# A change to a kernel

A Trainium2 kernel in Tile. Each change is traced through the code before it is run; then its result is given, and at the end why.

## The inputs

The reference program's inputs, by name, type and shape:

~~~text
x: float32 [4, 1024, 256]
ctx_1024: float32 [4, 154, 256]
L0_attn_norm_w: float32 [256]
L0_attn_in_proj_w: float32 [256, 1024]
L0_attn_A_proj_w: float32 [512, 512]
L0_attn_A_proj_b: float32 [512]
L0_attn_A_base: float32 [16]
L0_attn_B_proj_w: float32 [512, 16]
L0_attn_C_proj_w: float32 [512, 16]
L0_attn_D: float32 [512]
L0_attn_out_proj_w: float32 [512, 256]
L0_xattn_Wq: float32 [256, 256]
L0_xattn_bq: float32 [256]
L0_xattn_Wk: float32 [256, 256]
L0_xattn_bk: float32 [256]
L0_xattn_Wv: float32 [256, 256]
L0_xattn_bv: float32 [256]
L0_xattn_Wo: float32 [256, 256]
L0_xattn_bo: float32 [256]
L0_ffn_ln1_g: float32 [256]
L0_ffn_ln1_b: float32 [256]
L0_ffn_ln2_g: float32 [256]
L0_ffn_ln2_b: float32 [256]
L0_ffn_Wq: float32 [256, 256]
L0_ffn_bq: float32 [256]
L0_ffn_Wk: float32 [256, 256]
L0_ffn_bk: float32 [256]
L0_ffn_Wv: float32 [256, 256]
L0_ffn_bv: float32 [256]
L0_ffn_Wo: float32 [256, 256]
L0_ffn_bo: float32 [256]
L0_ffn_Wr: float32 [256, 8]
L0_ffn_br: float32 [8]
L0_ffn_e_w1: float32 [8, 256, 1024]
L0_ffn_e_b1: float32 [8, 1024]
L0_ffn_e_w2: float32 [8, 1024, 256]
L0_ffn_e_b2: float32 [8, 256]
~~~

## The kernel

This version passes the check below. Parts that the changes do not touch are left out, as marked.

~~~python
from contextlib import ExitStack
import concourse.bass as bass
import concourse.tile as tile
from concourse import mybir
from concourse._compat import with_exitstack
from concourse.masks import make_causal_mask, make_identity
F32 = mybir.dt.float32
BF16 = mybir.dt.bfloat16
AF = mybir.ActivationFunctionType
ALU = mybir.AluOpType
AX = mybir.AxisListType
PSUM = bass.MemoryType.PSUM
P = 128
B, T, D = 4, 1024, 256
NT = B * T // P
TB = T // P
DIN, NS = 512, 16
S = 154
# ... lines 19 to 24 stand in the diff
MASK = -1e30
BLK = 512
NJ = BLK // P
NTOK = B * T
XW = 260
TOPK = 2
MB = 256
MJ = MB // P
NB = (TOPK * NTOK + E * (MB - 1)) // MB
NOWHERE = float(1 << 24)
BIG = float(1 << 20)
I32 = mybir.dt.int32
@with_exitstack
def decoder_layer(ctx: ExitStack, tc: tile.TileContext, out: bass.AP, a: dict):
    nc = tc.nc
    xf = a["x"].rearrange("b (t p) d -> p (b t) d", p=P)
    of = out.rearrange("b (t p) d -> p (b t) d", p=P)
    const = ctx.enter_context(tc.tile_pool(name="const", bufs=1))
    small = ctx.enter_context(tc.tile_pool(name="small", bufs=2))
    xs = const.tile([P, NT, D], F32, name="xs")
    for b in range(B):
        nc.sync.dma_start(out=xs[:, b * TB : (b + 1) * TB, :], in_=xf[:, b * TB : (b + 1) * TB, :])
    ident = const.tile([P, P], F32, name="ident")
# ... lines 48 to 61 stand in the diff
    nc.vector.memset(eps_rms, EPS_RMS)
    one16 = const.tile([P, 1], F32, name="one16")
    nc.vector.tensor_reduce(one16, ident[:, HD::HP], AX.X, ALU.add)
    below = const.tile([P, P], BF16, name="below")
    nc.gpsimd.memset(below, 1.0)
    nc.gpsimd.affine_select(
        out=below, in_=below, compare_op=ALU.is_ge, fill=0.0, base=-1, pattern=[[1, P]], channel_multiplier=-1
    )
    ones = const.tile([P, P], BF16, name="ones")
    nc.vector.memset(ones, 1.0)
    tok_i = const.tile([P, NT], I32, name="tok_i")
    nc.gpsimd.iota(tok_i, pattern=[[P, NT]], base=0, channel_multiplier=1)
    tok = const.tile([P, NT], F32, name="tok")
    nc.vector.tensor_copy(tok, tok_i)
    first_i = const.tile([P, E], I32, name="first_i")
    nc.gpsimd.iota(first_i, pattern=[[NTOK, E]], base=0, channel_multiplier=0)
    free = const.tile([P, E], F32, name="free")
    nc.vector.tensor_copy(free, first_i)
    slot0 = const.tile([P, E], F32, name="slot0")
    nc.vector.tensor_copy(slot0, first_i)
    dram = ctx.enter_context(tc.tile_pool(name="dram", bufs=1, space=bass.MemoryType.DRAM))
    routed = dram.tile([E * NTOK, XW], F32, name="routed")
    plain = dram.tile([NTOK, D], F32, name="plain")
    parts = dram.tile([TOPK * NTOK, D], F32, name="parts")
    b1s = dram.tile([E, P, FF // P], F32, name="b1s")
    with tc.tile_pool(name="fill", bufs=1) as fp:
        rows = 16
        zero = fp.tile([P, rows, XW], F32, name="zero")
        nc.gpsimd.memset(zero, 0.0)
        nc.gpsimd.memset(zero[:, :, D : D + 1], NOWHERE)
        per = E * NTOK // P
        rv = routed.rearrange("(p r) w -> p r w", p=P)
        for r0 in range(0, per, rows):
            nc.gpsimd.dma_start(out=rv[:, r0 : r0 + rows, :], in_=zero)
        eb1 = fp.tile([P, E, FF // P], F32, name="eb1")
# ... lines 97 to 100 left out
        nc.scalar.activation(out_, var, AF.Sqrt, bias=eps)
# ... lines 102 to 109 left out
    def norm(dst, src, n, tag):
        mv = stats(src, n, tag)
        r = small.tile([P, n], F32, tag=f"r_{tag}", name=f"r_{tag}")
        rstd(r, mv[:, :, 1], eps_ln)
        for j in range(n):
            nc.vector.tensor_scalar(
                dst[:, j, :], src[:, j, :], mv[:, j, 0:1], r[:, j : j + 1], ALU.subtract, ALU.mult
            )
    with ExitStack() as ss:
        wp = ss.enter_context(tc.tile_pool(name="s_w", bufs=1))
        pp = ss.enter_context(tc.tile_pool(name="s_prep", bufs=2))
        sp = ss.enter_context(tc.tile_pool(name="s_scan", bufs=2))
        ps_p = ss.enter_context(tc.tile_pool(name="s_psp", bufs=4, space=PSUM))
        dp = ss.enter_context(tc.tile_pool(name="s_dram", bufs=2, space=bass.MemoryType.DRAM))
# ... lines 124 to 140 left out
        def prepare(blk):
            xb = xs[:, blk * NJ : (blk + 1) * NJ, :]
# ... lines 143 to 153 left out
            for k in range(2):
                tp = ps_p.tile([P, BLK], F32, tag="pp", name="tp")
# ... lines 156 to 171 left out
            rows = dp.tile([2, NS, BLK], F32, tag="rows", name="rows")
# ... lines 173 to 181 left out
        for blk in range(nblk):
            xin, sz, am, rows = ready
# ... lines 184 to 186 left out
            for n in range(NS):
                bcb = sp.tile([P, 2, BLK], F32, tag="bcb", name="bcb", bufs=3)
                nc.sync.dma_start(out=bcb, in_=rows[:, n, :].partition_broadcast(P))
# ... lines 190 to 192 left out
                nc.vector.tensor_mul(db, xin, bcb[:, 0:1, :].to_broadcast([P, 4, BLK]))
                h = sp.tile([P, 4, BLK], F32, tag="h", name="h")
                for c in range(4):
                    nc.vector.tensor_tensor_scan(
                        h[:, c, :], da[:, c, :], db[:, c, :],
                        0.0 if first else carry[:, n, c : c + 1], ALU.mult, ALU.add,
# ... lines 199 to 201 left out
                nc.gpsimd.tensor_mul(h, h, bcb[:, 1:2, :].to_broadcast([P, 4, BLK]))
                for c in range(4):
                    nc.tensor.matmul(ys[c], ident, h[:, c, :], start=n == 0, stop=n == NS - 1)
                if n == NS // 2 and blk + 1 < nblk:
                    ready = prepare(blk + 1)
            for c in range(4):
                nc.vector.scalar_tensor_tensor(xin[:, c, :], xin[:, c, :], d_s[:, c : c + 1], ys[c], ALU.mult, ALU.add)
                nc.vector.tensor_mul(xin[:, c, :], xin[:, c, :], sz[:, c, :])
            for j in range(NJ):
                ps = ps_p.tile([P, BLK], F32, tag="pp", name="ps_o")
                for c in range(4):
                    nc.tensor.matmul(ps[:, :D], xin[:, c, j * P : (j + 1) * P], w_o[:, c, :], start=c == 0, stop=c == 3)
                nc.vector.tensor_add(xs[:, blk * NJ + j, :], xs[:, blk * NJ + j, :], ps[:, :D])
    top = ctx.enter_context(tc.tile_pool(name="top", bufs=1))
    gate = top.tile([P, NT, E], F32, name="gate")
    gsel = top.tile([P, NT, TOPK], F32, name="gsel")
    nsel = top.tile([P, NT], F32, name="nsel")
    g2 = top.tile([P, 2], F32, name="ln2_g")
# ... lines 220 to 391 stand in the diff
            wload(n, [P, 2], a[f"L0_ffn_{n}"].rearrange("(k p) -> p k", p=P)) for n in ("ln1_g", "ln1_b")
        )
# ... lines 394 to 527 stand in the diff
            ps = ps_1.tile([P, n], F32, tag="ps1", name="ps1")
            for k in range(2):
                nc.tensor.matmul(ps, w1[:, k, f * P : (f + 1) * P], hT[:, k, :], start=k == 0, stop=k == 1)
            nc.scalar.activation(mid[:, f, :], ps, AF.Gelu, bias=bias[:, f : f + 1])
        return mid
    def second(ps, mid, w2, j):
        for f in range(FF // P):
            nc.tensor.matmul(ps, mid[:, f, j * P : (j + 1) * P], w2[:, f, :], start=f == 0, stop=f == FF // P - 1)
    with ExitStack() as ss:
        rp = ss.enter_context(tc.tile_pool(name="r_tab", bufs=1))
        most = rp.tile([P, 1], F32, name="most")
        nc.vector.tensor_reduce(most, nsel, AX.X, ALU.max)
        extra = rp.tile([P, 1], BF16, name="extra")
        nc.vector.tensor_scalar(extra, most, float(TOPK), None, ALU.is_gt)
        info = rp.tile([P, 1], F32, name="info")
        with tc.tile_pool(name="r_ps", bufs=1, space=PSUM) as rps:
            ps = rps.tile([P, 1], F32, name="n_extra")
            nc.tensor.matmul(ps, ones, extra, start=True, stop=True)
            nc.vector.tensor_copy(info, ps)
        flag = rp.tile([P, 1], I32, name="flag")
        nc.vector.tensor_copy(flag, info)
        cnt = rp.tile([P, E], F32, name="cnt")
        nc.vector.tensor_sub(cnt, free, slot0)
        step_i = rp.tile([P, NTOK // MB], I32, name="step_i")
        nc.gpsimd.iota(step_i, pattern=[[MB, NTOK // MB]], base=0, channel_multiplier=0)
        step = rp.tile([P, 1, NTOK // MB], F32, name="step")
        nc.vector.tensor_copy(step[:, 0, :], step_i)
        begun = rp.tile([P, E, NTOK // MB], F32, name="begun")
        nc.vector.tensor_tensor(
            begun, cnt.unsqueeze(2).to_broadcast([P, E, NTOK // MB]), step.to_broadcast([P, E, NTOK // MB]), ALU.is_gt
        )
        nc.vector.tensor_reduce(cnt, begun, AX.X, ALU.add)
# ... lines 560 to 564 left out
        nc.gpsimd.iota(num_i, pattern=[[1, NB]], base=0, channel_multiplier=0)
# ... lines 566 to 583 left out
        many = nc.values_load(flag[0:1, 0:1], min_val=0, max_val=P)
        with tc.If(many == 0) as branch:
            with ExitStack() as sb:
                wp = sb.enter_context(tc.tile_pool(name="e_w", bufs=2))
                mp = sb.enter_context(tc.tile_pool(name="e_mid", bufs=2))
# ... lines 589 to 591 left out
                def results(mid, w2, to):
                    y = mp.tile([P, MJ, D], F32, tag="y", name="y")
                    for j in range(MJ):
# ... lines 595 to 597 left out
                        scatter(
                            nc.gpsimd.indirect_dma_start(
                                out=parts, out_offset=bass.IndirectOffsetOnAxis(ap=to[:, j : j + 1], axis=0),
                                in_=y[:, j, :], in_offset=None,
                                bounds_check=TOPK * NTOK - 1, oob_is_err=False,
# ... lines 603 to 605 left out
                before = None
                sb.enter_context(tc.manual_schedule(engines={mybir.EngineType.SP}))
                for n in range(NB):
                    e = nc.sync.value_load(tab[0:1, 0, n : n + 1], min_val=0, max_val=E - 1)
                    s0 = nc.sync.value_load(tab[0:1, 1, n : n + 1], min_val=0, max_val=E * NTOK - MB)
# ... lines 611 to 616 left out
                    bias = wp.tile([P, FF // P], F32, tag="bias", name="bias")
                    nc.sync.dma_start(out=bias, in_=b1s[bass.ds(e, 1)].rearrange("e p f -> p (e f)"))
                    to = mp.tile([P, MJ], I32, tag="to", name="to")
                    nc.vector.tensor_copy(to, xr[:, :, D])
                    hT = mp.tile([P, 2, MB], F32, tag="hT", name="hT")
                    for k in range(2):
                        ps = ps_t.tile([P, MB], F32, tag="tp", name="tp")
# ... lines 624 to 629 left out
                    before = (mid, w2, to)
# ... lines 631 to 642 left out
        with branch.Else():
            with ExitStack() as sb:
                wp = sb.enter_context(tc.tile_pool(name="d_w", bufs=1))
                mp = sb.enter_context(tc.tile_pool(name="d_mid", bufs=2))
# ... lines 647 to 659 left out
                for e in range(E):
# ... lines 661 to 664 left out
                    bias = wp.tile([P, FF // P], F32, tag="bias", name="bias")
# ... lines 666 to 676 left out
_OUT = ((B, T, D), "float32")
# ... lines 678 to 687 left out
    shape, dtype = _OUT
# ... lines 689 to 693 left out
~~~

## The check

Each version is built for the chip and then run in the instruction-level simulator with its race detector on. The run must end, and the outputs must be finite and agree with the reference within bounds. A version can fail by a data race, a semaphore race, a deadlock, NaN or inf, wrong values, a read of memory that it has not written, or a refusal by the build. The simulator fills memory that was never written with NaN and refuses most reads of bytes that still belong to an earlier tile. Tile gives a tile its slot at its first write; tiles of one tag take their slots in the order in which the code first writes them, while other ready work may be reordered; a deadlock over slots is found when the kernel is built.

## Change 1, to the kernel above

~~~diff
--- before.py
+++ after.py
@@ -19,6 +19,8 @@
 SK = S // 2
 H, HD = 16, 16
 HP = 32
+HV = HD + 1
+WV = (H - 1) * HV + HP
 NCH = H * HP // P
 E, FF = 8, 1024
 EPS_LN, EPS_RMS = 1e-5, 1e-6
@@ -48,14 +50,8 @@
     make_identity(nc, ident)
     identb = const.tile([P, P], BF16, name="identb")
     nc.vector.tensor_copy(identb, ident)
-    mask_qk = const.tile([P, P], BF16, name="mask_qk")
+    mask_qk = const.tile([P, P], F32, name="mask_qk")
     make_causal_mask(nc, mask_qk, mask_val=MASK)
-    mask_kq = const.tile([P, P], BF16, name="mask_kq")
-    nc.gpsimd.memset(mask_kq, 0.0)
-    nc.gpsimd.affine_select(
-        out=mask_kq, in_=mask_kq, compare_op=ALU.is_ge, fill=MASK, base=0,
-        pattern=[[1, P]], channel_multiplier=-1,
-    )
     eps_ln = const.tile([P, 1], F32, name="eps_ln")
     nc.vector.memset(eps_ln, EPS_LN)
     eps_rms = const.tile([P, 1], F32, name="eps_rms")
@@ -220,172 +216,213 @@
     nc.sync.dma_start(out=g2, in_=a["L0_ffn_ln2_g"].rearrange("(k p) -> p k", p=P))
     b2 = top.tile([P, 2], F32, name="ln2_b")
     nc.sync.dma_start(out=b2, in_=a["L0_ffn_ln2_b"].rearrange("(k p) -> p k", p=P))
-    mpad = [top.tile([P, 4, HP], F32, name=f"mpad{i}") for i in range(4)]
-    for m in mpad:
-        nc.vector.memset(m, 0.0)
-    turn = [0]
     scattered = {}
     def scatter(dma, to):
         for x in scattered.setdefault(to, []):
             tc.declare_no_dep(dma.ins, x, reason="rows of their own")
         scattered[to].append(dma.ins.name)
     with ExitStack() as ss:
+        cp = ss.enter_context(tc.tile_pool(name="a_const", bufs=1))
         ap_ = ss.enter_context(tc.tile_pool(name="a_work", bufs=2))
-        ps_s = ss.enter_context(tc.tile_pool(name="a_pss", bufs=2, space=PSUM))
-        ps_o = ss.enter_context(tc.tile_pool(name="a_pso", bufs=2, space=PSUM))
-        ps_m = ss.enter_context(tc.tile_pool(name="a_psm", bufs=2, space=PSUM))
+        ps_s = ss.enter_context(tc.tile_pool(name="a_pss", bufs=3, space=PSUM))
+        ps_o = ss.enter_context(tc.tile_pool(name="a_pso", bufs=1, space=PSUM))
+        ps_m = ss.enter_context(tc.tile_pool(name="a_psm", bufs=1, space=PSUM))
         def mm_tile(name):
             return ps_m.tile([P, BLK], F32, tag="mm", name=name)
-        def heads(v):
-            return v.rearrange("p (h i) -> p h i", i=HP)[:, :, :HD]
+        def heads(v, i):
+            return v[:, : H * i].rearrange("p (h i) -> p h i", i=i)[:, :, :HD]
+        mpads = [cp.tile([P, NJ, 4, HP], F32, name=f"mpad{i}") for i in range(2)]
+        for m in mpads:
+            nc.gpsimd.memset(m, 0.0)
+        vss = [cp.tile([P, TB, WV], F32, name=f"vs{i}") for i in range(2)]
+        for v in vss:
+            nc.gpsimd.memset(v, 1.0)
+        turns = {"m": 0, "v": 0}
+        def turn(which, of_):
+            turns[which] += 1
+            return of_[turns[which] % len(of_)]
+        def early(shape, name):
+            return ap_.tile(shape, F32, tag="early", name=name, bufs=2)
+        def late(shape, name):
+            return ap_.tile(shape, F32, tag="late", name=name, bufs=3)
+        def lazy(pool, shape, name):
+            got = []
+            def get():
+                if not got:
+                    got.append(pool(shape, name))
+                return got[0]
+            return get
         class Weights:
-            def __init__(self, pool, name):
+            def __init__(self, name):
                 def padded(n):
-                    raw = pool.tile([P, 2, D], F32, tag="raw", name=f"{name}_raw_{n}", bufs=2)
+                    w = cp.tile([P, 2, H * HP], F32, tag=n, name=f"{name}_{n}")
+                    nc.gpsimd.memset(w, 0.0)
+                    raw = early([P, 2, D], f"{name}_raw_{n}")
                     nc.sync.dma_start(out=raw, in_=a[f"{name}_{n}"].rearrange("(k p) n -> p k n", p=P))
-                    w = pool.tile([P, 2, H * HP], F32, name=f"{name}_{n}")
-                    nc.gpsimd.memset(w, 0.0)
                     for k in range(2):
-                        nc.gpsimd.tensor_copy(heads(w[:, k, :]), raw[:, k, :].rearrange("p (h i) -> p h i", i=HD))
+                        nc.gpsimd.tensor_copy(heads(w[:, k, :], HP), raw[:, k, :].rearrange("p (h i) -> p h i", i=HD))
                     return w
                 def column_padded(n):
-                    v = pool.tile([P, NCH], F32, name=f"{name}_{n}")
+                    v = cp.tile([P, NCH], F32, tag=n, name=f"{name}_{n}")
                     nc.vector.memset(v, 0.0)
                     src = a[f"{name}_{n}"].rearrange("(c g i) -> g i c", g=4, i=HD)
                     for g in range(4):
                         nc.sync.dma_start(out=v[g * HP : g * HP + HD, :], in_=src[g])
                     return v
-                self.q, self.k, self.v = padded("Wq"), padded("Wk"), padded("Wv")
+                def square(n):
+                    w = cp.tile([P, 2, D], F32, tag=n, name=f"{name}_{n}")
+                    nc.sync.dma_start(out=w, in_=a[f"{name}_{n}"].rearrange("(k p) n -> p k n", p=P))
+                    return w
+                def row(n):
+                    w = cp.tile([P, D], F32, tag=n, name=f"{name}_{n}")
+                    nc.sync.dma_start(out=w, in_=a[f"{name}_{n}"].partition_broadcast(P))
+                    return w
+                self.q, self.k = padded("Wq"), padded("Wk")
                 self.bq, self.bk = column_padded("bq"), column_padded("bk")
                 nc.vector.tensor_scalar(self.bk, self.bk, one16, None, ALU.add)
-                raw = pool.tile([P, D], F32, name=f"{name}_bv_raw")
-                nc.sync.dma_start(out=raw, in_=a[f"{name}_bv"].partition_broadcast(P))
-                self.bv = pool.tile([P, H * HP], F32, name=f"{name}_bv")
-                nc.vector.memset(self.bv, 0.0)
-                nc.vector.memset(self.bv.rearrange("p (h i) -> p h i", i=HP)[:, :, HD : HD + 1], 1.0)
-                nc.vector.tensor_copy(heads(self.bv), raw.rearrange("p (h i) -> p h i", i=HD))
-                self.o = pool.tile([P, 2, D], F32, name=f"{name}_Wo")
-                nc.sync.dma_start(out=self.o, in_=a[f"{name}_Wo"].rearrange("(k p) n -> p k n", p=P))
-                self.bo = pool.tile([P, D], F32, name=f"{name}_bo")
-                nc.sync.dma_start(out=self.bo, in_=a[f"{name}_bo"].partition_broadcast(P))
-        def transposed(dst, src, n, scale=None, bias=None):
+                self.v, self.bv, self.o, self.bo = square("Wv"), row("bv"), square("Wo"), row("bo")
+        def transposed(dst, src, n, k, scale=None, bias=None):
+            ps = mm_tile("tp")
+            for j in range(n):
+                nc.tensor.transpose(ps[:, j * P : (j + 1) * P], src[:, j, k * P : (k + 1) * P], ident)
+            if scale is None:
+                nc.vector.tensor_copy(dst[:, k, :], ps[:, : n * P])
+            else:
+                nc.vector.tensor_scalar(
+                    dst[:, k, :], ps[:, : n * P], scale[:, k : k + 1], bias[:, k : k + 1], ALU.mult, ALU.add
+                )
+        def project(dst, w, b, xT, c):
+            n = xT.shape[2]
+            ps = mm_tile("proj")
             for k in range(2):
-                ps = mm_tile("tp")
-                for j in range(n):
-                    nc.tensor.transpose(ps[:, j * P : (j + 1) * P], src[:, j, k * P : (k + 1) * P], ident)
-                if scale is None:
-                    nc.vector.tensor_copy(dst[:, k, :], ps[:, : n * P])
-                else:
-                    nc.vector.tensor_scalar(
-                        dst[:, k, :], ps[:, : n * P], scale[:, k : k + 1], bias[:, k : k + 1], ALU.mult, ALU.add
-                    )
-        def project(dst, w, b, xT):
-            n = xT.shape[2]
-            for c in range(NCH):
-                ps = mm_tile("proj")
-                for k in range(2):
-                    nc.tensor.matmul(ps[:, :n], w[:, k, c * P : (c + 1) * P], xT[:, k, :], start=k == 0, stop=k == 1)
-                nc.scalar.activation(dst[:, c, :], ps[:, :n], AF.Identity, bias=b[:, c : c + 1])
+                nc.tensor.matmul(ps[:, :n], w[:, k, c * P : (c + 1) * P], xT[:, k, :], start=k == 0, stop=k == 1)
+            nc.scalar.activation(dst, ps[:, :n], AF.Identity, bias=b[:, c : c + 1])
         def values(dst, w, xT):
             n = xT.shape[2]
             ps = mm_tile("vals")
             for k in range(2):
-                nc.tensor.matmul(ps[:n, :], xT[:, k, :], w.v[:, k, :], start=k == 0, stop=k == 1)
-            nc.vector.tensor_add(dst, ps[:n, :], w.bv[:n, :])
-        def attend(w, qT, kT, vs, keys, diag):
-            for c in range(NCH):
+                nc.tensor.matmul(ps[:n, :D], xT[:, k, :], w.v[:, k, :], start=k == 0, stop=k == 1)
+            nc.vector.tensor_add(
+                heads(dst, HV), ps[:n, :D].rearrange("p (h i) -> p h i", i=HD),
+                w.bv[:n, :].rearrange("p (h i) -> p h i", i=HD),
+            )
+        def largest(qT, kT, c, keys, diag):
+            m = turn("m", mpads)
+            n_all = [sum(x for _, x in keys) if diag is None else (diag + j + 1) * P for j in range(NJ)]
+            jobs = []
+            twice = small.tile([P, NJ, 4], F32, tag="twice", name="twice") if max(n_all) > BLK else None
+            def few(j0, pair):
+                n = n_all[j0]
+                ps = ps_s.tile([P, 2, BLK], F32, tag="sc", name="ps_max")
+                for j in range(j0, j0 + 2):
+                    for i in range(2):
+                        r = slice((2 * pair + i) * HP, (2 * pair + i + 1) * HP)
+                        nc.tensor.matmul(
+                            ps[:, i, (j - j0) * n : (j - j0 + 1) * n], qT[r, j * P : (j + 1) * P], kT[r, c, :n],
+                            start=True, stop=True,
+                        )
+                nc.vector.tensor_reduce(
+                    m[:, j0 : j0 + 2, 2 * pair : 2 * pair + 2, HD].rearrange("p j i -> p i j"),
+                    ps[:, :, : 2 * n].rearrange("p i (j n) -> p i j n", n=n), AX.X, ALU.max, negate=True,
+                )
+            def many(j, s0, pair):
+                n = n_all[j]
+                s1 = min(n, s0 + BLK)
+                ps = ps_s.tile([P, 2, BLK], F32, tag="sc", name="ps_max")
+                for i in range(2):
+                    r = slice((2 * pair + i) * HP, (2 * pair + i + 1) * HP)
+                    nc.tensor.matmul(
+                        ps[:, i, : s1 - s0], qT[r, j * P : (j + 1) * P], kT[r, c, s0:s1], start=True, stop=True
+                    )
+                if s1 == n:
+                    x = ps[:, :, s1 - s0 - P : s1 - s0]
+                    nc.vector.tensor_add(x, x, mask_qk.unsqueeze(1).to_broadcast([P, 2, P]))
+                to = twice[:, j, 2 * pair : 2 * pair + 2] if s0 else m[:, j, 2 * pair : 2 * pair + 2, HD]
+                nc.vector.tensor_reduce(to, ps[:, :, : s1 - s0], AX.X, ALU.max, negate=True)
+            def put():
+                if twice is not None:
+                    nc.vector.tensor_tensor(m[:, :, :, HD], m[:, :, :, HD], twice, ALU.min)
+                tp = mm_tile("shift")
                 for j in range(NJ):
-                    m = mpad[turn[0] % len(mpad)]
-                    turn[0] += 1
-                    q = slice(j * P, (j + 1) * P)
-                    n = sum(x for _, x in keys) if diag is None else (diag + j + 1) * P
-                    g = 0
-                    while g < 4:
-                        per = 2 if n <= BLK else 1
-                        ps = ps_s.tile([P, 2, BLK], F32, tag="sc", name="ps_max")
-                        for i in range(per):
-                            r = slice((g + i) * HP, (g + i + 1) * HP)
-                            for s0 in range(0, n, BLK):
-                                s1 = min(n, s0 + BLK)
-                                at = i + s0 // BLK
-                                cut = diag is not None and s1 == n
-                                nc.tensor.matmul(
-                                    ps[:, at, : s1 - s0], qT[r, c, q], kT[r, c, s0:s1], start=True, stop=not cut
-                                )
-                                if cut:
-                                    nc.tensor.matmul(
-                                        ps[:, at, s1 - s0 - P : s1 - s0], identb, mask_qk, start=False, stop=True
-                                    )
-                        if per == 2:
-                            nc.vector.tensor_reduce(m[:, g : g + 2, HD], ps[:, :, :n], AX.X, ALU.max, negate=True)
-                        else:
-                            nc.vector.tensor_reduce(
-                                m[:, g, HD : HD + 1], ps.rearrange("p i n -> p (i n)")[:, :n], AX.X, ALU.max, negate=True
-                            )
-                        g += per
-                    tp = mm_tile("shift")
-                    nc.tensor.transpose(tp[:, :P], m.rearrange("p g i -> p (g i)"), ident)
-                    nc.vector.tensor_add(qT[:, c, q], qT[:, c, q], tp[:, :P])
-            oT = ap_.tile([P, NCH, BLK], F32, tag="oT", name="oT", bufs=1)
+                    nc.tensor.transpose(tp[:, j * P : (j + 1) * P], m[:, j].rearrange("p g i -> p (g i)"), ident)
+                nc.vector.tensor_add(qT, qT, tp)
+            if diag is None:
+                for j0 in range(0, NJ, 2):
+                    for pair in (1, 0):
+                        jobs.append(lambda j0=j0, pair=pair: few(j0, pair))
+            else:
+                for j in reversed(range(NJ)):
+                    for s0 in range(0, n_all[j], BLK):
+                        for pair in (1, 0):
+                            jobs.append(lambda j=j, s0=s0, pair=pair: many(j, s0, pair))
+            jobs.append(put)
+            return jobs
+        def weighing(qT, kT, vs, c, keys, diag, oT):
+            used = [x for x in range(len(keys)) if diag is None or x < diag + NJ]
             waiting = []
+            o = []
+            jobs = []
             def weigh():
-                o, c, kt, n, off, pair, pt, end = waiting.pop(0)
+                kt, n, off, pts = waiting.pop(0)
+                if not o:
+                    o.append(ps_o.tile([P, BLK], F32, tag="o", name="ps_o"))
+                for g in range(4):
+                    nc.tensor.matmul(
+                        o[0][g * HP : (g + 1) * HP, off:],
+                        vs[:n, kt, (4 * c + g) * HV : (4 * c + g) * HV + HP],
+                        pts[g // 2][:n, g % 2, off:], start=kt == 0, stop=kt == used[-1],
+                    )
+                if kt == used[-1]:
+                    nc.vector.tensor_copy(oT[c], o[0])
+            def logits(kt, pair):
+                k0, n = keys[kt]
+                off = 0 if diag is None else max(0, kt - diag) * P
+                cut = diag is not None and kt >= diag
+                if pair == 0:
+                    if len(waiting) > 1:
+                        weigh()
+                    waiting.append((kt, n, off, []))
+                ps = ps_s.tile([P, 2, BLK], F32, tag="sc", name="ps_exp")
                 for i in range(2):
-                    g = 2 * pair + i
-                    nc.tensor.matmul(
-                        o[g * HP : (g + 1) * HP, off:],
-                        vs[:n, kt, (4 * c + g) * HP : (4 * c + g + 1) * HP],
-                        pt[:n, i, off:], start=kt == 0, stop=kt == end,
+                    r = slice((2 * pair + i) * HP, (2 * pair + i + 1) * HP)
+                    nc.tensor.matmul(ps[:n, i, off:], kT[r, c, k0 : k0 + n], qT[r, off:], start=True, stop=True)
+                pt = ap_.tile([P, 2, BLK], F32, tag="pt", name="pt", bufs=6)
+                nc.scalar.activation(pt[:n, :, off:], ps[:n, :, off:], AF.Exp, scale=HD**-0.5)
+                if cut:
+                    x = pt[:n, :, off : off + P]
+                    nc.gpsimd.affine_select(
+                        out=x, in_=x, compare_op=ALU.is_ge, fill=0.0, base=0,
+                        pattern=[[0, 2], [1, P]], channel_multiplier=-1,
                     )
-                if kt == end and pair == 1:
-                    nc.vector.tensor_copy(oT[:, c, :], o)
-            for c in range(NCH):
-                o = ps_o.tile([P, BLK], F32, tag="o", name="ps_o")
-                used = [x for x in range(len(keys)) if diag is None or x < diag + NJ]
-                for kt in used:
-                    k0, n = keys[kt]
-                    off = 0 if diag is None else max(0, kt - diag) * P
-                    cut = diag is not None and kt >= diag
-                    for pair in range(2):
-                        ps = ps_s.tile([P, 2, BLK], F32, tag="sc", name="ps_exp")
-                        for i in range(2):
-                            g = 2 * pair + i
-                            r = slice(g * HP, (g + 1) * HP)
-                            nc.tensor.matmul(
-                                ps[:n, i, off:], kT[r, c, k0 : k0 + n], qT[r, c, off:], start=True, stop=not cut
-                            )
-                            if cut:
-                                nc.tensor.matmul(ps[:n, i, off : off + P], identb, mask_kq, start=False, stop=True)
-                        pt = ap_.tile([P, 2, BLK], F32, tag="pt", name="pt", bufs=4)
-                        nc.scalar.activation(pt[:n, :, off:], ps[:n, :, off:], AF.Exp, scale=HD**-0.5)
-                        waiting.append((o, c, kt, n, off, pair, pt, used[-1]))
-                        if len(waiting) > 2:
-                            weigh()
-            while waiting:
-                weigh()
-            res = ap_.tile([P, 2, BLK], F32, tag="res", name="res")
-            on = ap_.tile([P, NJ, D], F32, tag="on", name="on", bufs=1)
-            for j in range(NJ):
+                waiting[-1][3].append(pt)
+            for kt in used:
+                for pair in range(2):
+                    jobs.append(lambda kt=kt, pair=pair: logits(kt, pair))
+            def rest():
+                while waiting:
+                    weigh()
+            jobs.append(rest)
+            return jobs
+        def joined(oT, res):
+            on = lazy(late, [P, NJ, D], "on")
+            def back(j):
                 tp = mm_tile("back")
                 for c in range(NCH):
-                    nc.tensor.transpose(tp[:, c * P : (c + 1) * P], oT[:, c, j * P : (j + 1) * P], ident)
+                    nc.tensor.transpose(tp[:, c * P : (c + 1) * P], oT[c][:, j * P : (j + 1) * P], ident)
                 th = tp.rearrange("p (h i) -> p h i", i=HP)
                 rec = small.tile([P, H, 1], F32, tag="rec", name="rec")
                 nc.vector.reciprocal(rec, th[:, :, HD : HD + 1])
                 nc.vector.tensor_mul(
-                    on[:, j, :].rearrange("p (h i) -> p h i", i=HD), th[:, :, :HD], rec.to_broadcast([P, H, HD])
+                    on()[:, j, :].rearrange("p (h i) -> p h i", i=HD), th[:, :, :HD], rec.to_broadcast([P, H, HD])
                 )
-            transposed(res, on, NJ)
-            return res
+            return [lambda j=j: back(j) for j in range(NJ)] + [lambda k=k: transposed(res(), on(), NJ, k) for k in range(2)]
         def output(w, res, j):
             ps = mm_tile("wo")
             for k in range(2):
                 nc.tensor.matmul(ps[:, :D], res[:, k, j * P : (j + 1) * P], w.o[:, k, :], start=k == 0, stop=k == 1)
             return ps[:, :D]
-        fwp = ss.enter_context(tc.tile_pool(name="f_w", bufs=1))
-        fw = Weights(fwp, "L0_ffn")
         def wload(name, shape, src):
-            t = fwp.tile(shape, F32, name=name)
+            t = cp.tile(shape, F32, name=name)
             nc.sync.dma_start(out=t, in_=src)
             return t
         g1, b1 = (
@@ -394,134 +431,211 @@
         wr = wload("Wr", [P, 2, E], a["L0_ffn_Wr"].rearrange("(k p) e -> p k e", p=P))
         br = wload("br", [P, E], a["L0_ffn_br"].partition_broadcast(P))
         eb2 = wload("e_b2", [E, D], a["L0_ffn_e_b2"])
-        with tc.tile_pool(name="x_w", bufs=1) as wp, tc.tile_pool(name="x_work", bufs=2) as xp:
-            w = Weights(wp, "L0_xattn")
-            for b in range(B):
-                cx = xp.tile([SK, 2, D], F32, tag="cx", name="cx")
-                nc.sync.dma_start(out=cx, in_=a["ctx_1024"][b].rearrange("(c p) d -> p c d", p=SK))
-                cxT = xp.tile([P, 2, S], F32, tag="cxT", name="cxT")
+        held = {}
+        class Group:
+            def __init__(self):
+                self.before, self.units = [], []
+        def context(b):
+            grp = Group()
+            cxT = lazy(early, [P, 2, S], "cxT")
+            kT = ap_.tile([P, NCH, T], F32, tag="kT", name="kT")
+            vs = turn("v", vss)
+            cx = lazy(early, [SK, 2, D], "cx")
+            do = grp.before.append
+            if b == 0:
+                do(lambda: held.update(x=Weights("L0_xattn")))
+            def load():
+                nc.sync.dma_start(out=cx(), in_=a["ctx_1024"][b].rearrange("(c p) d -> p c d", p=SK))
+            def turned(k):
+                ps = mm_tile("cxT")
+                for i in range(2):
+                    nc.tensor.transpose(ps[:, i * SK : (i + 1) * SK], cx()[:, i, k * P : (k + 1) * P], ident[:SK, :SK])
+                nc.vector.tensor_copy(cxT()[:, k, :], ps[:, :S])
+            do(load)
+            for k in range(2):
+                do(lambda k=k: turned(k))
+            for c in range(NCH):
+                do(lambda c=c: project(kT[:, c, :S], held["x"].k, held["x"].bk, cxT(), c))
+            for i in range(2):
+                do(lambda i=i: values(vs[:SK, i, :], held["x"], cxT()[:, :, i * SK : (i + 1) * SK]))
+            for half in range(T // BLK):
+                blk = b * (T // BLK) + half
+                xb = xs[:, blk * NJ : (blk + 1) * NJ, :]
+                u = lazy(early, [P, NJ, D], "u")
+                uT = lazy(early, [P, 2, BLK], "uT")
+                qTs = [ap_.tile([P, BLK], F32, tag="qT", name="qT", bufs=12) for _ in range(NCH)]
+                oT = [ap_.tile([P, BLK], F32, tag="oT", name="oT", bufs=5) for _ in range(NCH)]
+                res = lazy(late, [P, 2, BLK], "res")
+                do(lambda u=u, xb=xb: norm(u(), xb, NJ, "x"))
                 for k in range(2):
-                    ps = mm_tile("cxT")
-                    for i in range(2):
-                        nc.tensor.transpose(ps[:, i * SK : (i + 1) * SK], cx[:, i, k * P : (k + 1) * P], ident[:SK, :SK])
-                    nc.vector.tensor_copy(cxT[:, k, :], ps[:, :S])
-                kT = xp.tile([P, NCH, S], F32, tag="kT", name="kT")
-                project(kT, w.k, w.bk, cxT)
-                vs = xp.tile([SK, 2, H * HP], F32, tag="vs", name="vs")
-                for i in range(2):
-                    values(vs[:, i, :], w, cxT[:, :, i * SK : (i + 1) * SK])
-                for blk in range(b * T // BLK, (b + 1) * T // BLK):
-                    xb = xs[:, blk * NJ : (blk + 1) * NJ, :]
-                    u = xp.tile([P, NJ, D], F32, tag="u", name="u", bufs=1)
-                    norm(u, xb, NJ, "x")
-                    uT = xp.tile([P, 2, BLK], F32, tag="uT", name="uT")
-                    transposed(uT, u, NJ)
-                    qT = xp.tile([P, NCH, BLK], F32, tag="qT", name="qT")
-                    project(qT, w.q, w.bq, uT)
-                    nc.gpsimd.tensor_add(xb, xb, w.bo.unsqueeze(1).to_broadcast([P, NJ, D]))
-                    res = attend(w, qT, kT, vs, [(0, SK), (SK, SK)], None)
+                    do(lambda u=u, uT=uT, k=k: transposed(uT(), u(), NJ, k))
+                for c in range(NCH):
+                    do(lambda uT=uT, q=qTs[c], c=c: project(q, held["x"].q, held["x"].bq, uT(), c))
+                do(lambda xb=xb: nc.gpsimd.tensor_add(xb, xb, held["x"].bo.unsqueeze(1).to_broadcast([P, NJ, D])))
+                def add(j, xb=xb, res=res):
+                    nc.vector.tensor_add(xb[:, j, :], xb[:, j, :], output(held["x"], res(), j))
+                after = joined(oT, res) + [lambda j=j, add=add: add(j) for j in range(NJ)]
+                keys = [(0, SK), (SK, SK)]
+                for c in range(NCH):
+                    grp.units.append((
+                        largest(qTs[c], kT, c, keys, None), weighing(qTs[c], kT, vs, c, keys, None, oT),
+                        after if c == NCH - 1 else [],
+                    ))
+            return grp
+        def route(blk, xb, vb):
+            tl = slice(blk * NJ, (blk + 1) * NJ)
+            us = [lazy(late, [P, NJ, XW], f"row{i}") for i in range(TOPK)]
+            hb = lazy(late, [P, 2, BLK], "hb")
+            sel = small.tile([P, NJ, E], BF16, tag="sel", name="sel")
+            jobs = []
+            def rows():
+                u = us[0]()
+                norm(u[:, :, :D], vb, NJ, "h2")
+                nc.sync.dma_start(out=plain.rearrange("(n p) d -> p n d", p=P)[:, tl, :], in_=u[:, :, :D])
+                nc.gpsimd.tensor_copy(us[1]()[:, :, :D], u[:, :, :D])
+                for i in range(TOPK):
+                    nc.gpsimd.memset(us[i]()[:, :, D:], 0.0)
+                    nc.gpsimd.tensor_scalar(us[i]()[:, :, D], tok[:, tl], float(i * NTOK), None, ALU.add)
+            def choose(j):
+                ps = mm_tile("router")
+                for k in range(2):
+                    nc.tensor.matmul(ps[:, :E], hb()[:, k, j * P : (j + 1) * P], wr[:, k, :], start=k == 0, stop=k == 1)
+                lg = small.tile([P, E], F32, tag="lg", name="lg")
+                nc.vector.tensor_add(lg, ps[:, :E], br)
+                best = small.tile([P, E], F32, tag="best", name="best")
+                nc.vector.max(best, lg)
+                low = small.tile([P, 1], F32, tag="low", name="low")
+                nc.vector.tensor_scalar_mul(low, best[:, 0:1], -1.0)
+                ex = small.tile([P, E], F32, tag="ex", name="ex")
+                nc.scalar.activation(ex, lg, AF.Exp, bias=low)
+                kept = small.tile([P, E], F32, tag="kept", name="kept")
+                nc.vector.scalar_tensor_tensor(kept, lg, best[:, 1:2], ex, ALU.is_ge, ALU.mult)
+                nc.vector.tensor_scalar(sel[:, j, :], lg, best[:, 1:2], None, ALU.is_ge)
+                total = small.tile([P, 1], F32, tag="total", name="total")
+                nc.vector.tensor_reduce(total, kept, AX.X, ALU.add)
+                nc.vector.reciprocal(total, total)
+                gt = gate[:, blk * NJ + j, :]
+                nc.vector.tensor_scalar(gt, kept, total, None, ALU.mult)
+                tp = mm_tile("gateT")
+                nc.tensor.transpose(tp[:E, :P], gt, ident)
+                gT = small.tile([E, P], F32, tag="gT", name="gT")
+                nc.vector.tensor_copy(gT, tp[:E, :P])
+                ps = mm_tile("bias2")
+                nc.tensor.matmul(ps[:, :D], gT, eb2, start=True, stop=True)
+                nc.vector.tensor_add(xb[:, j, :], xb[:, j, :], ps[:, :D])
+            def places():
+                ps = mm_tile("ranks")
+                nc.tensor.matmul(ps[:, : NJ * E], below, sel.rearrange("p j e -> p (j e)"), start=True, stop=True)
+                nc.tensor.matmul(
+                    ps[:, NJ * E : 2 * NJ * E], ones, sel.rearrange("p j e -> p (j e)"), start=True, stop=True
+                )
+                slot = small.tile([P, NJ, E], F32, tag="slot", name="slot")
+                for j in range(NJ):
+                    nc.vector.tensor_add(slot[:, j, :], ps[:, j * E : (j + 1) * E], free)
+                    nc.vector.tensor_add(free, free, ps[:, (NJ + j) * E : (NJ + j + 1) * E])
+                nc.vector.tensor_reduce(nsel[:, tl], sel, AX.X, ALU.add)
+                off = small.tile([P, NJ, E], F32, tag="off", name="off")
+                nc.vector.tensor_scalar(off, sel, -BIG, BIG, ALU.mult, ALU.add)
+                for i in range(TOPK):
+                    at = small.tile([P, NJ, E], F32, tag=f"at{i}", name=f"at{i}")
+                    nc.vector.tensor_tensor(at, slot, off, (ALU.add, ALU.subtract)[i])
+                    place = small.tile([P, NJ], F32, tag=f"place{i}", name=f"place{i}")
+                    nc.vector.tensor_reduce(place, at, AX.X, (ALU.min, ALU.max)[i])
                     for j in range(NJ):
-                        nc.vector.tensor_add(xb[:, j, :], xb[:, j, :], output(w, res, j))
-        with tc.tile_pool(name="f_work", bufs=1) as fp:
-            w = fw
-            for b in range(B):
-                v = fp.tile([P, TB, D], F32, tag="v", name="v")
-                norm(v, xs[:, b * TB : (b + 1) * TB, :], TB, "v")
-                kT = fp.tile([P, NCH, T], F32, tag="kT", name="kT")
-                vs = fp.tile([P, TB, H * HP], F32, tag="vs", name="vs")
-                qTs = []
-                for half in range(T // BLK):
-                    vb = v[:, half * NJ : (half + 1) * NJ, :]
-                    u = fp.tile([P, NJ, D], F32, tag="u", name="u")
-                    norm(u, vb, NJ, "h")
-                    hT = fp.tile([P, 2, BLK], F32, tag="hT", name="hT")
-                    transposed(hT, u, NJ, g1, b1)
-                    qT = fp.tile([P, NCH, BLK], F32, tag="qT", name="qT", bufs=2)
-                    project(qT, w.q, w.bq, hT)
-                    qTs.append(qT)
-                    project(kT[:, :, half * BLK : (half + 1) * BLK], w.k, w.bk, hT)
+                        nc.vector.scalar_tensor_tensor(
+                            at[:, j, :], at[:, j, :], place[:, j : j + 1], gate[:, blk * NJ + j, :], ALU.is_equal, ALU.mult
+                        )
+                    nc.vector.tensor_reduce(gsel[:, tl, i], at, AX.X, ALU.add)
+                    place_i = small.tile([P, NJ], I32, tag=f"place_i{i}", name=f"place_i{i}")
+                    nc.vector.tensor_copy(place_i, place)
                     for j in range(NJ):
-                        values(vs[:, half * NJ + j, :], w, hT[:, :, j * P : (j + 1) * P])
-                    nc.gpsimd.tensor_add(vb, vb, w.bo.unsqueeze(1).to_broadcast([P, NJ, D]))
-                for half in range(T // BLK):
-                    blk = b * (T // BLK) + half
-                    xb = xs[:, blk * NJ : (blk + 1) * NJ, :]
-                    vb = v[:, half * NJ : (half + 1) * NJ, :]
-                    res = attend(w, qTs[half], kT, vs, [(x * P, P) for x in range(TB)], half * NJ)
-                    for j in range(NJ):
-                        nc.vector.tensor_add(vb[:, j, :], vb[:, j, :], output(w, res, j))
-                    nc.gpsimd.tensor_add(xb, xb, vb)
-                    tl = slice(blk * NJ, (blk + 1) * NJ)
-                    us = [fp.tile([P, NJ, XW], F32, tag=f"row{i}", name=f"row{i}") for i in range(TOPK)]
-                    u = us[0]
-                    norm(u[:, :, :D], vb, NJ, "h2")
-                    nc.sync.dma_start(out=plain.rearrange("(n p) d -> p n d", p=P)[:, tl, :], in_=u[:, :, :D])
-                    nc.gpsimd.tensor_copy(us[1][:, :, :D], u[:, :, :D])
-                    for i in range(TOPK):
-                        nc.gpsimd.memset(us[i][:, :, D:], 0.0)
-                        nc.gpsimd.tensor_scalar(us[i][:, :, D], tok[:, tl], float(i * NTOK), None, ALU.add)
-                    hb = fp.tile([P, 2, BLK], F32, tag="hb", name="hb")
-                    transposed(hb, u, NJ, g2, b2)
-                    sel = small.tile([P, NJ, E], BF16, tag="sel", name="sel")
-                    for j in range(NJ):
-                        ps = mm_tile("router")
-                        for k in range(2):
-                            nc.tensor.matmul(ps[:, :E], hb[:, k, j * P : (j + 1) * P], wr[:, k, :], start=k == 0, stop=k == 1)
-                        lg = small.tile([P, E], F32, tag="lg", name="lg")
-                        nc.vector.tensor_add(lg, ps[:, :E], br)
-                        best = small.tile([P, E], F32, tag="best", name="best")
-                        nc.vector.max(best, lg)
-                        low = small.tile([P, 1], F32, tag="low", name="low")
-                        nc.vector.tensor_scalar_mul(low, best[:, 0:1], -1.0)
-                        ex = small.tile([P, E], F32, tag="ex", name="ex")
-                        nc.scalar.activation(ex, lg, AF.Exp, bias=low)
-                        kept = small.tile([P, E], F32, tag="kept", name="kept")
-                        nc.vector.scalar_tensor_tensor(kept, lg, best[:, 1:2], ex, ALU.is_ge, ALU.mult)
-                        nc.vector.tensor_scalar(sel[:, j, :], lg, best[:, 1:2], None, ALU.is_ge)
-                        total = small.tile([P, 1], F32, tag="total", name="total")
-                        nc.vector.tensor_reduce(total, kept, AX.X, ALU.add)
-                        nc.vector.reciprocal(total, total)
-                        gt = gate[:, blk * NJ + j, :]
-                        nc.vector.tensor_scalar(gt, kept, total, None, ALU.mult)
-                        tp = mm_tile("gateT")
-                        nc.tensor.transpose(tp[:E, :P], gt, ident)
-                        gT = small.tile([E, P], F32, tag="gT", name="gT")
-                        nc.vector.tensor_copy(gT, tp[:E, :P])
-                        ps = mm_tile("bias2")
-                        nc.tensor.matmul(ps[:, :D], gT, eb2, start=True, stop=True)
-                        nc.vector.tensor_add(xb[:, j, :], xb[:, j, :], ps[:, :D])
-                    ps = mm_tile("ranks")
-                    nc.tensor.matmul(ps[:, : NJ * E], below, sel.rearrange("p j e -> p (j e)"), start=True, stop=True)
-                    slot = small.tile([P, NJ, E], F32, tag="slot", name="slot")
-                    sums = mm_tile("sums")
-                    nc.tensor.matmul(sums[:, : NJ * E], ones, sel.rearrange("p j e -> p (j e)"), start=True, stop=True)
-                    for j in range(NJ):
-                        nc.vector.tensor_add(slot[:, j, :], ps[:, j * E : (j + 1) * E], free)
-                        nc.vector.tensor_add(free, free, sums[:, j * E : (j + 1) * E])
-                    nc.vector.tensor_reduce(nsel[:, tl], sel, AX.X, ALU.add)
-                    off = small.tile([P, NJ, E], F32, tag="off", name="off")
-                    nc.vector.tensor_scalar(off, sel, -BIG, BIG, ALU.mult, ALU.add)
-                    for i in range(TOPK):
-                        at = small.tile([P, NJ, E], F32, tag=f"at{i}", name=f"at{i}")
-                        nc.vector.tensor_tensor(at, slot, off, (ALU.add, ALU.subtract)[i])
-                        place = small.tile([P, NJ], F32, tag=f"place{i}", name=f"place{i}")
-                        nc.vector.tensor_reduce(place, at, AX.X, (ALU.min, ALU.max)[i])
-                        for j in range(NJ):
-                            nc.vector.scalar_tensor_tensor(
-                                at[:, j, :], at[:, j, :], place[:, j : j + 1], gate[:, blk * NJ + j, :], ALU.is_equal, ALU.mult
-                            )
-                        nc.vector.tensor_reduce(gsel[:, tl, i], at, AX.X, ALU.add)
-                        place_i = small.tile([P, NJ], I32, tag=f"place_i{i}", name=f"place_i{i}")
-                        nc.vector.tensor_copy(place_i, place)
-                        for j in range(NJ):
-                            scatter(
-                                nc.gpsimd.indirect_dma_start(
-                                    out=routed, out_offset=bass.IndirectOffsetOnAxis(ap=place_i[:, j : j + 1], axis=0),
-                                    in_=us[i][:, j, :], in_offset=None,
-                                    bounds_check=E * NTOK - 1, oob_is_err=False,
-                                ),
-                                "routed",
-                            )
+                        scatter(
+                            nc.gpsimd.indirect_dma_start(
+                                out=routed, out_offset=bass.IndirectOffsetOnAxis(ap=place_i[:, j : j + 1], axis=0),
+                                in_=us[i]()[:, j, :], in_offset=None,
+                                bounds_check=E * NTOK - 1, oob_is_err=False,
+                            ),
+                            "routed",
+                        )
+            jobs.append(rows)
+            for k in range(2):
+                jobs.append(lambda k=k: transposed(hb(), us[0](), NJ, k, g2, b2))
+            for j in range(NJ):
+                jobs.append(lambda j=j: choose(j))
+            jobs.append(places)
+            return jobs
+        def sequence(b):
+            grp = Group()
+            do = grp.before.append
+            if b == 0:
+                do(lambda: held.update(f=Weights("L0_ffn")))
+            v = [ap_.tile([P, NJ, D], F32, tag="v", name="v", bufs=4) for _ in range(T // BLK)]
+            kT = ap_.tile([P, NCH, T], F32, tag="kT", name="kT")
+            vs = turn("v", vss)
+            qTs = []
+            for half in range(T // BLK):
+                blk = b * (T // BLK) + half
+                vb = v[half]
+                u = lazy(early, [P, NJ, D], "u")
+                hT = lazy(early, [P, 2, BLK], "hT")
+                qs = [ap_.tile([P, BLK], F32, tag="qT", name="qT", bufs=12) for _ in range(NCH)]
+                qTs.append(qs)
+                do(lambda vb=vb, blk=blk: norm(vb, xs[:, blk * NJ : (blk + 1) * NJ, :], NJ, "v"))
+                do(lambda vb=vb, u=u: norm(u(), vb, NJ, "h"))
+                for k in range(2):
+                    do(lambda u=u, hT=hT, k=k: transposed(hT(), u(), NJ, k, g1, b1))
+                for c in range(NCH):
+                    do(lambda q=qs[c], hT=hT, c=c: project(q, held["f"].q, held["f"].bq, hT(), c))
+                    do(lambda half=half, hT=hT, c=c: project(kT[:, c, half * BLK : (half + 1) * BLK], held["f"].k, held["f"].bk, hT(), c))
+                for j in range(NJ):
+                    do(lambda half=half, hT=hT, j=j: values(vs[:, half * NJ + j, :], held["f"], hT()[:, :, j * P : (j + 1) * P]))
+                do(lambda vb=vb: nc.gpsimd.tensor_add(vb, vb, held["f"].bo.unsqueeze(1).to_broadcast([P, NJ, D])))
+            for half in range(T // BLK):
+                blk = b * (T // BLK) + half
+                xb = xs[:, blk * NJ : (blk + 1) * NJ, :]
+                vb = v[half]
+                oT = [ap_.tile([P, BLK], F32, tag="oT", name="oT", bufs=5) for _ in range(NCH)]
+                res = lazy(late, [P, 2, BLK], "res")
+                def add(j, vb=vb, res=res):
+                    nc.vector.tensor_add(vb[:, j, :], vb[:, j, :], output(held["f"], res(), j))
+                after = joined(oT, res) + [lambda j=j, add=add: add(j) for j in range(NJ)]
+                after.append(lambda xb=xb, vb=vb: nc.gpsimd.tensor_add(xb, xb, vb))
+                after += route(blk, xb, vb)
+                keys = [(x * P, P) for x in range(TB)]
+                for c in range(NCH):
+                    grp.units.append((
+                        largest(qTs[half][c], kT, c, keys, half * NJ),
+                        weighing(qTs[half][c], kT, vs, c, keys, half * NJ, oT),
+                        after if c == NCH - 1 else [],
+                    ))
+            return grp
+        def merge(*lists):
+            at = [((i + 0.5) / len(x), k, i) for k, x in enumerate(lists) for i in range(len(x))]
+            for _, k, i in sorted(at):
+                lists[k][i]()
+        steps = [(context, b) for b in range(B)] + [(sequence, b) for b in range(B)]
+        group = steps[0][0](steps[0][1])
+        for job in group.before:
+            job()
+        for job in group.units[0][0]:
+            job()
+        left = []
+        for s in range(len(steps)):
+            following = steps[s + 1][0](steps[s + 1][1]) if s + 1 < len(steps) else None
+            ahead = list(following.before) if following else []
+            count = len(group.units)
+            for i, (_, weigh_jobs, after) in enumerate(group.units):
+                if i + 1 < count:
+                    n = -(-len(ahead) // (count - 1 - i))
+                    side, ahead = ahead[:n], ahead[n:]
+                    find = group.units[i + 1][0]
+                else:
+                    side, find = [], following.units[0][0] if following else []
+                merge(weigh_jobs, find, left + side)
+                left = after
+            group = following
+        for job in left:
+            job()
     def expert_block(w1, w2, bias, hT, n, mp, ps_1):
         mid = mp.tile([P, FF // P, n], F32, tag="mid", name="mid")
         for f in range(FF // P):
~~~

### Trace

1. Hunks in order.
- Constants: `HV` = 17, `WV` = 15*17+32 = 287.
- Masks: `mask_qk` becomes F32 and `mask_kq` goes.
- Attention pools: `a_pss` 3 bufs of two banks, `a_pso` 1, `a_psm` 1; new `a_const` with two `mpads`, two `vss` and weights tagged by name; tags `early` (2), `late` (3), `pt` (6).
- `Weights`, `largest`, `weighing`, `joined`: the work becomes lists of closures.
- Driver: `context`, `route`, `sequence`, `merge`; tags `qT` (12), `oT` (5), `v` (4), `kT` (2).

2. PSUM: 3*2 + 1 + 1 = 8 banks, and the scan pools are closed by then. This fits exactly.

3. SBUF, bytes per partition.
- const: xs 32768 plus about 2240.
- top: about 1470.
- a_const: 4096 (mpads) + 18368 (8*287*4*2) + 8192 (Wq, Wk) + 4096 (Wv, Wo) + 2048 (bv, bo) + about 1250 = 38050.
- a_work: kT 32768, early 8192, late 3*4160 = 12480, qT 24576, oT 10240, pt 24576, v 16384 = 129216.
- Together about 203750 of 212992 (the 208 KiB that the Trainium skill's SBUF page gives as usable).
- `small` holds the rest. Its visible tiles come to about 3 KiB with two buffers, and the `stats` tiles, whose lines are left out, should be under 2 KiB more.

The margin is about 4 KiB. No overflow follows from the printed lines.

4. Is the new value layout fully written? `values` fills columns h*17..h*17+15, and column h*17+16 keeps the 1.0 of `nc.gpsimd.memset(v, 1.0)`. The slice `(4 * c + g) * HV : ... + HP` for head 15 is 255:287, the tile's end. Output rows 17..31 of each group mix in the next head's columns: finite, and `back` reads only `th[:, :, :HD]` and column `HD`. Context writes `vs[:SK, 0..1]` and reads `[:77, 0..1]`.

5. `few`: n = 154, so two query tiles occupy columns 0:154 and 154:308 of one bank, below 512. Each matmul is its own group, and a second `start=True` clears bits, not data. The two row tiles i = 0, 1 go to different banks, as the Trainium skill's PSUM page requires. The reduce reads `2 * n` columns, all written.

6. `many` at diag 0: n = 128..512, `twice` is None and s0 only 0. At diag 4: n = 640..1024, s0 in {0, 512}. For n = 640 the second pass covers 128 columns and `x` is 0:128, the diagonal block; the first pass has s1 = 512, not n, so it takes no mask. `twice` is written for every j and pair before `put`. Both values are negated maxima, and `ALU.min` picks the larger maximum. `tensor_add(x, x, mask)` has one PSUM input and one SBUF input, fp32 out: legal on the Vector engine.

7. Does removing the key-side mask let future keys through? Exp is taken unmasked, then `affine_select` keeps column − partition >= 0 over `pt[:n, :, off : off + P]`, pattern `[[0, 2], [1, P]]`. With kt = diag + t, off = 128t, this is the causal rule; it selects, so large values vanish. An overflow would need a masked score 350 above the visible maximum, far from 16-wide heads with ordinary weights. GpSimd touches only SBUF here.

8. `weigh`: kt = 0 has off = 0 in every case, so `start=kt == 0` writes the whole bank, each g in its own quadrant. At kt = 2, `waiting` holds two complete entries and one is drained before new `pt` tiles: at most 4 + 2 = 6 live. `oT[c]` is copied at the last kt, from a fully written `o`.

9. Driver. The first group runs `before` and unit 0's `largest` up front. Unit i then merges its weighing, unit i+1's `largest`, and leftovers plus a share of the next group's `before`. With 8 units, `ahead` is exhausted at unit 6, so the next group's `units[0][0]` at unit 7 finds its qT and kT written. List order inside `merge` is kept.

10. Slot tags.
- `qT`: sequence(0).before has 35 jobs, 5 per unit; its fifth qT is job 22, in unit 4, when units 0..3 have freed theirs.
- `oT`: half 1's first takes the fifth slot; its second comes in unit 5, after half 0's four `back` jobs in unit 4.
- `late`: on, res, row0, row1, hb; `row1` needs `on`, last read by `transposed`, and hb needs res, last read by `add`, both earlier.
- `early`: raw, raw, cx, cxT, u, uT; each tile's last read precedes the first write two tiles on.
- `v`: sequence(b+1) writes after `left` of sequence(b-1) in the same list.
- `vss`: context(2) and sequence(0) share index 1, and context(2)'s weighing has ended by then.

11. `held.update(f=Weights("L0_ffn"))` runs in unit 0 of context(3), with tag `Wo` in a one-buffer pool. Old `Wo` is still read by `output(held["x"], ...)` in unit 4 and in sequence(0)'s unit 0, both written later in the code. Does the new load close a cycle? It waits for the old tile's release, which needs those matmuls. They need oT, `late` and `mm` tiles. Earlier `mm` tiles that read new weights are projections with new `Wq`, `Wk`, `Wv`, whose old readers ended in context(3).before; none reads new `Wo`. Its first reader is in sequence(0)'s unit 4, after the last old reader.

12. A correction to that closure: queue order also matters. If SP stood still at the `Wo` load, `bo` behind it would stall, then `nc.gpsimd.tensor_add(vb, vb, ...bo...)`, then the `affine_select` of sequence(0)'s unit 0 behind that on GpSimd, and the matmuls around the leftover `output`. That would be a loop. It needs the load to be placed ahead of ready work; Tile takes other ready work first and `bo` has a tag of its own, free already. No data or tag edge closes the loop, so this remains a risk, not a finding.

13. The other old weights: `q`, `k`, `v`, `bv` and `bo` of `x` are last read in context(3).before, traced during context(2). `bk` and `bq` likewise. Late binding through `held["x"]` and `held["f"]` keeps the names apart.

14. `xs`: context(b) reads xb in `norm` before adding `bo`, then adds the output. sequence(0) reads batch 0 in context(3), after context(0)'s leftovers ran in context(1). context(3)'s leftovers run in sequence(0), before sequence(3).before. Order holds.

15. `places`: both matmuls go to one bank, columns 0:32 and 32:64, with no accumulation, and are read afterwards. `free` advances half by half in block order, so ranks stay consistent. Scatter rows are written by norm, copy and memset first.

16. Forecast: nothing certain to fail was found. Riskiest is the one-buffer `Wo` handed over while old readers are still to come. It is closed by sequence(0)'s `output(held["f"], res(), j)`, the new tile's first reader, standing after the last old reader. A deadlock there and the narrow SBUF margin are the remaining doubts. A pass is expected.

Verdict before the run: it passes the check (chance of passing: 69 in 100).

### Result

The version passed the check. It also gave the right result on a Trainium2 chip.

## Why change 1 passed

A near version deadlocked:

~~~text
DeadlockException: Deadlock detected!
Tile v_6930 (needed by I-7546, InstTensorScalarPtr from kernel.py::111) is waiting for a slot of tag 'v' (without tag= or offset=, a tile's tag is its name) of pool 'a_work' (bufs=3); all of that tag's slots are held by v_6078, v_6079, v_6929.
If the tiles on a line above must be live at the same time, raise bufs= for their tag or give some of them another tag.
  line 799, in kernel: with tile.TileContext(nc) as tc:
~~~

From that version to this one (the hunks that bear on the fault; 13 others are left out):

~~~diff
--- before.py
+++ after.py
@@ -242,11 +242,13 @@
             turns[which] += 1
             return of_[turns[which] % len(of_)]
-        def four(shape, name):
-            return ap_.tile(shape, F32, tag="four", name=name, bufs=5)
-        def lazy(shape, name):
+        def early(shape, name):
+            return ap_.tile(shape, F32, tag="early", name=name, bufs=2)
+        def late(shape, name):
+            return ap_.tile(shape, F32, tag="late", name=name, bufs=3)
+        def lazy(pool, shape, name):
             got = []
             def get():
                 if not got:
-                    got.append(four(shape, name))
+                    got.append(pool(shape, name))
                 return got[0]
             return get
@@ -563,7 +566,9 @@
             return jobs
         def sequence(b):
-            w, grp = fw, Group()
+            grp = Group()
             do = grp.before.append
-            v = [ap_.tile([P, NJ, D], F32, tag="v", name="v", bufs=3) for _ in range(T // BLK)]
+            if b == 0:
+                do(lambda: held.update(f=Weights("L0_ffn")))
+            v = [ap_.tile([P, NJ, D], F32, tag="v", name="v", bufs=4) for _ in range(T // BLK)]
             kT = ap_.tile([P, NCH, T], F32, tag="kT", name="kT")
             vs = turn("v", vss)
~~~

Tag `v` is the place that the message names. `sequence(b)` names two `v` tiles, and the jobs of `sequence(b+1).before` are merged into its units. For b+1 > 0 there are 34 such jobs, 5 per unit to start with. Counted from 0, job 17 is half 1's `norm(vb, ...)`, so it falls in unit 3. Half 0's `after`, which last reads the old `v[0]`, runs as `left` in unit 4. Four tiles are therefore live at once, and `tag="v", name="v", bufs=4` holds them.

The near version had `bufs=3`. Its message fits: `v_6930`, needed by the `InstTensorScalarPtr` of `norm`, waits while `v_6078`, `v_6079` and `v_6929` hold all the slots. These are likely both halves of one batch and half 0 of the next.

Here, running other ready work does not free a slot. By the order printed here, half 0's `back` and `output` take `mm` tiles, from a one-buffer tag. They stand after the first `transposed` tile of the new half 1 (job 19, unit 3), which needs `v_6930`. The old tag `four` likely closed the same loop, since `on` stood behind the new `u`.

The rule is in the given facts: tiles of one tag are first written in code order. The message confirms the full tag. `bufs=3` with only the `early`/`late` split was not run.

The trace in hindsight. Step 10 decided it: its `v` line names the order that frees half 1's old tile (`left` before `side`). It omits the count that requires four buffers, half 0's old tile, whose last reads come only in unit 4.

Step 8 overcounts: "at most 4 + 2 = 6 live". `weigh` pops one entry before the new one is appended, so at most two entries, four `pt` tiles, await reading in code order; six slots leave two spare.

Step 3 rests on the left-out `stats` tiles, step 7 on a guess about score sizes, and step 12 on a guess about placement. The pass settles the SBUF margin and the `Wo` deadlock of steps 11 and 12. It also bounds step 7 for the check's inputs only.

To carry over. When the next group's preparation is interleaved with the current group's units, find the unit of each tile's first write and of the older tile's last read, and count the live tiles against `bufs`. Then check whether another tag's code order, here the one-buffer `mm`, puts the releasing work behind the waiting write.
